# A change to a kernel

A Trainium2 kernel in raw Bass for eight cores. Each change is traced through the code before it is run; then its result is given, and at the end why.

## The inputs

From the reference program:

~~~python
kernel_name = 'mk_macaron_d1_jaxref_1024_4acb8f'
def setup_inputs(seed: int = 0):
    np.random.seed(seed)
    _w = jnp.asarray
    def _L0_attn_setup():
        import jax, jax.numpy as jnp
        import numpy as np
        N_HEADS = 16
        key = jax.random.key(seed)
        k1, k2 = jax.random.split(key)
        B, N, D = (2, 2048, 1024)
        hidden_states = jax.random.normal(k1, (B, N, D), dtype=jnp.float32)
        std = 0.02 / np.sqrt(2.0 * 24 * D)
        queries_weight = jax.random.normal(k2, (D, D), dtype=jnp.float32) * std
        return {'hidden_states': hidden_states, 'queries_weight': queries_weight}
    _L0_attn_in = _L0_attn_setup()
    def _L0_ffn_setup():
        import jax, jax.numpy as jnp
        import numpy as np
        B, N, D = (4, 2048, 1024)
        SPARSITY = 0.01
        key = jax.random.key(seed)
        k1, k2, k3 = jax.random.split(key, 3)
        x = jax.random.normal(k1, (B, N, D), dtype=jnp.float32)
        spatial = jax.random.normal(k2, (D, D), dtype=jnp.float32) * 0.02
        freq = jnp.fft.fft(spatial, axis=-1)
        k = int(D * SPARSITY)
        mag = jnp.abs(freq)
        kth = jax.lax.top_k(mag, k)[0][:, -1:]
        w_sparse = jnp.where(mag >= kth, freq, 0.0 + 0j)
        bias = jax.random.normal(k3, (D,), dtype=jnp.float32) * 0.01
        return {'x': x, 'w_freq_real': jnp.real(w_sparse).astype(jnp.float32), 'w_freq_imag': jnp.imag(w_sparse).astype(jnp.float32), 'bias': bias}
    _L0_ffn_in = _L0_ffn_setup()
    _d = {
        "L0_attn_hidden_states": _L0_attn_in["hidden_states"],
        "L0_attn_queries_weight": _L0_attn_in["queries_weight"],
        "L0_ffn_w_freq_real": _L0_ffn_in["w_freq_real"],
        "L0_ffn_w_freq_imag": _L0_ffn_in["w_freq_imag"],
        "L0_ffn_bias": _L0_ffn_in["bias"],
    }
    _x0 = _d["L0_attn_hidden_states"]
    _d["L0_attn_hidden_states"] = jax.random.normal(jax.random.fold_in(jax.random.key(seed), 1), (8, 4096, 1024), dtype=_x0.dtype)
    del _x0
    return _d
~~~

## The kernel

This version passes the check below. Parts that the changes do not touch are left out, as marked.

~~~python
import contextlib
import numpy as np
import concourse.bass as bass
import concourse.mybir as mybir
from concourse.bass_utils import run_bass_kernel_spmd
F32 = mybir.dt.float32
F16 = mybir.dt.float16
F32R = mybir.dt.float32r
BF16 = mybir.dt.bfloat16
AF = mybir.ActivationFunctionType
ALU = mybir.AluOpType
AX = mybir.AxisListType
D = 1024
T = 4096
NG = T // 128
NP = NG // 2
NH = 16
EPS = 1e-5
SPL = 128.0
SPH = 80.0
WS = 256.0
QK = 1.0 / 512.0
VS = 8.0
VA = (1.0 - 1.0 / (VS * VS)) ** 0.5
TINY = 1e-36
NSLOT = 6
RING = [(1, 0), (1, 1)]
# ... lines 28 to 31 left out
RPOS = {item: i for i, item in enumerate(RING)}
BANKS = [0, 1, 4, 5, 2, 3, 6, 7]
GSLOT = {(0, 0): 0, (1, 0): 512, (1, 1): 1024, (0, 1): 1536}
def build_program():
    nc = bass.Bass("TRN2", target_bir_lowering=False)
    d_x = nc.dram_tensor("x", [T, D], F32, kind="ExternalInput")
    d_wq = nc.dram_tensor("wq", [D, D], F32, kind="ExternalInput")
    d_wra = nc.dram_tensor("wra", [512, D], F32, kind="ExternalInput")
    d_wrb = nc.dram_tensor("wrb", [512, D], F32, kind="ExternalInput")
    d_wia = nc.dram_tensor("wia", [512, D], F32, kind="ExternalInput")
    d_wib = nc.dram_tensor("wib", [512, D], F32, kind="ExternalInput")
    d_row0 = nc.dram_tensor("row0", [1, 2 * D], F32, kind="ExternalInput")
    d_bias = nc.dram_tensor("bias", [D], F32, kind="ExternalInput")
    d_tab = nc.dram_tensor("tab", [D, 512], F32, kind="ExternalInput")
    d_mask = nc.dram_tensor("mask128", [128, 128], F32, kind="ExternalInput")
    d_id = nc.dram_tensor("ident", [128, 128], F32, kind="ExternalInput")
    d_out = nc.dram_tensor("out", [T, D], F32, kind="ExternalOutput")
    with contextlib.ExitStack() as S0:
        E0 = S0.enter_context
        with contextlib.ExitStack() as S2:
            ps_all = S2.enter_context(nc.psum_tensor("ps_all", [128, 4096], F32))
        ps_T = E0(nc.psum_tensor("ps_T", [128, 1024], F32))
        ps_A = [E0(nc.psum_tensor("ps_A0", [128, 1024], F32)),
                E0(nc.psum_tensor("ps_A1", [128, 1024], F32))]
        ps_S = E0(nc.psum_tensor("ps_S", [128, 512], F32))
        ps_B = E0(nc.psum_tensor("ps_B", [128, 512], F32))
        def sem(name):
            return E0(nc.semaphore(name))
# ... lines 60 to 77 left out
        m_v = sem("m_v")
# ... lines 79 to 87 left out
        m_qq = sem("m_qq")
        m_qx = sem("m_qx")
        m_qy = sem("m_qy")
        m_dsm = sem("m_dsm")
        m_dbias = sem("m_dbias")
        m_bh = sem("m_bh")
        m_sz = sem("m_sz")
        m_dx = [sem("m_dx%d" % i) for i in range(NSLOT)]
        m_do = [sem("m_do%d" % i) for i in range(NSLOT)]
        m_bn = {k: sem("m_bn%d" % k) for k in (1, 2, 3)}
        m_mv = {k: sem("m_mv%d" % k) for k in (1, 2, 3)}
        m_ve = {k: sem("m_ve%d" % k) for k in (1, 2, 3)}
        m_rs = {k: sem("m_rs%d" % k) for k in (1, 2, 3)}
# ... lines 101 to 103 left out
        m_pu = {k: sem("m_pu%d" % k) for k in (1, 2, 3)}
        m_pv = {k: sem("m_pv%d" % k) for k in (1, 2, 3)}
        m_vu = sem("m_vu")
        m_vv = sem("m_vv")
        m_f = {k: sem("m_f%d" % k) for k in (1, 3)}
        m_e = {k: sem("m_e%d" % k) for k in (1, 2, 3)}
# ... lines 110 to 113 left out
        m_px = sem("m_px")
        m_py = sem("m_py")
# ... lines 116 to 120 left out
        m_su = sem("m_su")
        m_sv = sem("m_sv")
        m_o = sem("m_o")
        m_mu = {k: sem("m_mu%d" % k) for k in (2, 3)}
        s_ones = E0(nc.sbuf_tensor("s_ones", [128, 128], F32))
        smask = E0(nc.sbuf_tensor("smask", [128, 128], F32))
        sid = E0(nc.sbuf_tensor("sid", [128, 128], F32))
        gq = E0(nc.sbuf_tensor("gq", [128, 16], F32))
        sexp = E0(nc.sbuf_tensor("sexp", [128, 2], F32))
        snv = E0(nc.sbuf_tensor("snv", [128, 2], F32))
        scal = E0(nc.sbuf_tensor("scal", [128, 12], F32))
        bnst = {k: [E0(nc.sbuf_tensor("bnst%d%d" % (k, j), [128, 12], F32)) for j in range(2)]
                for k in (1, 2, 3)}
        mv = {k: [E0(nc.sbuf_tensor("mv%d%d" % (k, j), [128, 4], F32)) for j in range(2)]
              for k in (1, 2, 3)}
        rstd = {k: [E0(nc.sbuf_tensor("rstd%d%d" % (k, j), [128, 2], F32)) for j in range(2)]
                for k in (1, 2, 3)}
        with contextlib.ExitStack() as S1:
            E1 = S1.enter_context
            tst = E1(nc.sbuf_tensor("tst", [128, 4096], F32))
            fold = E1(nc.sbuf_tensor("fold", [128, 2048], F32))
            gf = E1(nc.sbuf_tensor("gf", [128, 2048], F32))
            tU = E1(nc.sbuf_tensor("tU", [128, 4096], F32R))
            tV = E1(nc.sbuf_tensor("tV", [128, 4096], F32R))
            gX = E1(nc.sbuf_tensor("gX", [128, 8192], F32R))
            gY = E1(nc.sbuf_tensor("gY", [128, 8192], F32R))
            with contextlib.ExitStack() as S4:
                row0 = S4.enter_context(nc.sbuf_tensor("row0_sb", [1, 2048], F32))
            uX = [E1(nc.sbuf_tensor("uX0", [128, 4096], F32R))]
            uY = [E1(nc.sbuf_tensor("uY0", [128, 4096], F32R))]
            with contextlib.ExitStack() as S4:
                E4 = S4.enter_context
                wst = [E4(nc.sbuf_tensor("wst0", [128, 4096], F32)),
                       E4(nc.sbuf_tensor("wst1", [128, 4096], F32))]
            uX.append(E1(nc.sbuf_tensor("uX1", [128, 4096], F32R)))
            uY.append(E1(nc.sbuf_tensor("uY1", [128, 4096], F32R)))
            junk = E1(nc.sbuf_tensor("junk", [128, 2048], F32))
        nA = [E0(nc.sbuf_tensor("nA%d" % j, [128, 1024], F32)) for j in range(2)]
        R = [E0(nc.sbuf_tensor("R%d" % j, [128, 1024], F32)) for j in range(2)]
        with contextlib.ExitStack() as S1:
            wqA = S1.enter_context(nc.sbuf_tensor("wqA", [128, 4096], F32))
        R += [E0(nc.sbuf_tensor("R%d" % j, [128, 1024], F32)) for j in range(2, NSLOT)]
        with contextlib.ExitStack() as S1:
            wqB = S1.enter_context(nc.sbuf_tensor("wqB", [128, 4096], F32))
        qU = E0(nc.sbuf_tensor("qU", [128, 2048], F16))
        qV = E0(nc.sbuf_tensor("qV", [128, 2048], F16))
        E0(nc.sbuf_tensor("pad5", [128, 1024], F32))
        qX = E0(nc.sbuf_tensor("qX", [128, 2048], F16))
        qY = E0(nc.sbuf_tensor("qY", [128, 2048], F16))
        sX = [E0(nc.sbuf_tensor("sX%d" % j, [128, 2048], F16)) for j in range(2)]
        sY = [E0(nc.sbuf_tensor("sY0", [128, 2048], F16))]
        with contextlib.ExitStack() as S1:
            vc = S1.enter_context(nc.sbuf_tensor("vc", [128, 1024], F32))
        sY.append(E0(nc.sbuf_tensor("sY1", [128, 2048], F16)))
        wMX = E0(nc.sbuf_tensor("wMX", [128, 8192], F16))
        with contextlib.ExitStack() as S1:
            vt = S1.enter_context(nc.sbuf_tensor("vt", [128, 2048], F32))
        vU = [E0(nc.sbuf_tensor("vU%d" % j, [128, 1024], F16)) for j in range(2)]
        vV = [E0(nc.sbuf_tensor("vV%d" % j, [128, 1024], F16)) for j in range(2)]
        sU = [E0(nc.sbuf_tensor("sU0", [128, 1024], F16))]
        sV = [E0(nc.sbuf_tensor("sV0", [128, 1024], F16))]
        wMY = E0(nc.sbuf_tensor("wMY", [128, 8192], F16))
        with contextlib.ExitStack() as S1:
            mst = [S1.enter_context(nc.sbuf_tensor("mst%d" % j, [128, 2048], F32))
                   for j in range(2)]
        sM = [E0(nc.sbuf_tensor("sM%d" % j, [128, 1024], F32)) for j in range(2)]
        n2 = [E0(nc.sbuf_tensor("n2%d" % j, [128, 1024], F32)) for j in range(2)]
        wQX = E0(nc.sbuf_tensor("wQX", [128, 8192], F16))
        sU.append(E0(nc.sbuf_tensor("sU1", [128, 1024], F16)))
        sV.append(E0(nc.sbuf_tensor("sV1", [128, 1024], F16)))
        E0(nc.sbuf_tensor("pad2", [128, 3072], F32))
        wQY = E0(nc.sbuf_tensor("wQY", [128, 8192], F16))
        pU = [E0(nc.sbuf_tensor("pU%d" % j, [128, 1024], F16)) for j in range(2)]
        E0(nc.sbuf_tensor("pad3", [128, 1024], F32))
        pV = [E0(nc.sbuf_tensor("pV%d" % j, [128, 1024], F16)) for j in range(2)]
        E0(nc.sbuf_tensor("pad4", [128, 1024], F32))
        pU.append(E0(nc.sbuf_tensor("pU2", [128, 1024], F16)))
        pV.append(E0(nc.sbuf_tensor("pV2", [128, 1024], F16)))
        sqj = E0(nc.sbuf_tensor("sqj", [128, 1024], F32))
        sbias = E0(nc.sbuf_tensor("sbias", [128, 1024], F32))
        block = E0(nc.Block())
        def tile128(buf, ob, j):
            return buf[:, 1024 * ob + 128 * j:1024 * ob + 128 * (j + 1)]
        def qbank(P, half):
            return 1 - half if P == NP - 1 else half
        def bank(i):
            return ps_all[:, 512 * i:512 * (i + 1)]
        def wqsrc(j):
            return (wqB if j < 4 else wqA)[:, 1024 * (j % 4):1024 * (j % 4 + 1)]
        def sc_(m, i):
            return scal[:, 6 * m + i:6 * m + i + 1]
        def sy_load(sy, g):
            sy.dma_start(R[g % NSLOT][:, :], d_x[128 * g:128 * (g + 1), :]
                         ).then_inc(m_dx[g % NSLOT], 16)
        @block.sync
        def _(sy):
            for t in range(4):
                if t >= 2:
                    sy.wait_ge(m_fold, 2 * (t - 1))
                for n, src_ in enumerate((d_wra, d_wrb, d_wia, d_wib)):
                    sy.dma_start(wst[t % 2][:, 1024 * n:1024 * (n + 1)],
                                 src_[128 * t:128 * (t + 1), :]
                                 ).then_inc((m_dwr if n < 2 else m_dwi)[t % 2], 16)
                if t == 0:
                    sy.dma_start(row0[:, :], d_row0.ap()).then_inc(m_drow, 16)
                if t < 2:
                    sy.dma_start(tst[:, 2048 * t:2048 * (t + 1)].rearrange("p (t a) -> p t a", a=512),
                                 d_tab[512 * t:512 * (t + 1), :].rearrange("(t p) a -> p t a", p=128)
                                 ).then_inc(m_dtab[t], 16)
            sy.dma_start(smask[:, :], d_mask.ap()).then_inc(m_dsm, 16)
            sy.dma_start(sid[:, :], d_id.ap()).then_inc(m_dsm, 16)
            sy.dma_start(sbias[:, :], d_bias.ap().unsqueeze(0).broadcast_to([128, D])
                         ).then_inc(m_dbias, 16)
            sy.wait_ge(m_tu, 2)
            sy.wait_ge(m_tv, 2)
            for g in range(2):
                sy_load(sy, g)
            sy.wait_ge(m_gx, 8)
            sy.wait_ge(m_gy, 8)
            sy.wait_ge(m_gq, 4)
            for h in range(2):
                if h:
                    sy.wait_ge(m_qq, 4)
                for j in range(4):
                    r0 = 512 * h + 128 * j
                    sy.dma_start(wqA[:, 1024 * j:1024 * (j + 1)], d_wq[r0:r0 + 128, :]
                                 ).then_inc(m_dq[h], 16)
            sy.wait_ge(m_v, 4)
            for j in range(4):
                sy.dma_start(wqB[:, 1024 * j:1024 * (j + 1)], d_wq[128 * j:128 * (j + 1), :]
                             ).then_inc(m_dq[2], 16)
            sy.wait_ge(m_qx, 4)
            sy.wait_ge(m_qy, 4)
            for g in range(2, NSLOT):
                sy_load(sy, g)
            for g in range(NG - 1):
                sy.wait_ge(m_e[3], g + 1)
                sy.dma_start(d_out[128 * g:128 * (g + 1), :], R[g % NSLOT][:, :]
                             ).then_inc(m_do[g % NSLOT], 16)
                if g + NSLOT < NG:
                    sy.wait_ge(m_do[g % NSLOT], 16 * (g // NSLOT + 1))
                    sy_load(sy, g + NSLOT)
            for h in range(2):
                sy.wait_ge(m_eh, h + 1)
                sy.dma_start(d_out[128 * (NG - 1):T, 512 * h:512 * (h + 1)],
                             R[(NG - 1) % NSLOT][:, 512 * h:512 * (h + 1)]
                             ).then_inc(m_doh, 16)
            for s in range(NSLOT):
                sy.wait_ge(m_do[s], 16 * len(range(s, NG - 1, NSLOT)))
            sy.wait_ge(m_doh, 32)
            sy.wait_ge(m_dsm, 32)
            sy.wait_ge(m_dbias, 16)
        def gp_scales(gp, m, undo):
            gp.wait_ge(m_nv, m + 1)
            gp.tensor_scalar(sc_(m, 5), snv[:, m:m + 1], TINY, None,
                             op0=ALU.add).then_inc(m_sc[m], 1)
            gp.wait_ge(m_sc[m], 1)
            gp.tensor_tensor(sc_(m, 0), sc_(m, 5), sexp[:, 0:1], op=ALU.pow).then_inc(m_sc[m], 1)
            gp.tensor_tensor(sc_(m, 1), sc_(m, 5), sexp[:, 1:2], op=ALU.pow).then_inc(m_sc[m], 1)
            gp.wait_ge(m_sc[m], 3)
            gp.tensor_scalar(sc_(m, 2), sc_(m, 0), WS * (SPH - 1.0), None,
                             op0=ALU.mult).then_inc(m_sc[m], 1)
            gp.tensor_scalar(sc_(m, 3), sc_(m, 0), WS * SPH, None,
                             op0=ALU.mult).then_inc(m_sc[m], 1)
            gp.tensor_scalar(sc_(m, 4), sc_(m, 1), undo / WS, None,
                             op0=ALU.mult).then_inc(m_sc[m], 1)
        def gp_rstd(gp, k, g):
            gp.wait_ge(m_mv[k], g + 1)
            if g >= 2:
                gp.wait_ge(m_n[k], g - 1)
            r2 = rstd[k][g % 2]
            if k == 1:
                gp.tensor_scalar(r2[:, 0:1], mv[k][g % 2][:, 1:2], EPS, None,
                                 op0=ALU.add).then_inc(m_ve[k], 1)
            else:
                vs2 = VS * VS if k == 2 else 1.0
                gp.tensor_scalar(r2[:, 0:1], mv[k][g % 2][:, 3:4], 1.0 / D / vs2, EPS / vs2,
                                 op0=ALU.mult, op1=ALU.add).then_inc(m_ve[k], 1)
            gp.wait_ge(m_ve[k], g + 1)
            gp.tensor_tensor(r2[:, 1:2], r2[:, 0:1], sexp[:, 0:1], op=ALU.pow).then_inc(m_rs[k], 1)
        def gp_bias(gp, k, g):
            r = R[g % NSLOT]
            gp.wait_ge(m_n[k], g + 1)
            gp.tensor_tensor(r[:, :], r[:, :], sbias[:, :], op=ALU.add).then_inc(m_b[k], 1)
        @block.gpsimd
        def _(gp):
            gp.memset(s_ones[:, :], 1.0).then_inc(m_ones, 1)
            gp.memset(sexp[:, 0:1], -0.5).then_inc(m_exp, 1)
            gp.memset(sexp[:, 1:2], 0.5).then_inc(m_exp, 1)
            gp.wait_ge(m_exp, 2)
            gp_rstd(gp, 1, 0)
            gp_rstd(gp, 1, 1)
            gp_scales(gp, 0, 0.5)
            gp.wait_ge(m_bh, 1)
            gp.wait_ge(m_my, 2)
            gp_bias(gp, 1, 0)
            gp.wait_ge(m_my, 4)
            gp_bias(gp, 1, 1)
            gp_scales(gp, 1, 1.0 / QK)
            gp.wait_ge(m_v, 4)
            for j in range(2):
                gp.memset(sU[j][:, :], 0.0).then_inc(m_sz, 1)
                gp.memset(sV[j][:, :], 0.0).then_inc(m_sz, 1)
            gp_rstd(gp, 2, 0)
            for P in range(NP):
                a, b, a1, b1, a2, b2 = [2 * P - 2 + i for i in range(6)]
                gp_rstd(gp, 2, b1)
                if P < NP - 1:
                    gp_rstd(gp, 1, a2)
                if P:
                    gp.wait_ge(m_n[2], b1 + 1)
                    gp_bias(gp, 3, b)
                if P < NP - 1:
                    gp_rstd(gp, 1, b2)
                    gp.wait_ge(m_n[1], b2 + 1)
                    gp_bias(gp, 1, a2)
                    gp_bias(gp, 1, b2)
                gp_rstd(gp, 3, a1)
                if P < NP - 1:
                    gp_rstd(gp, 2, a2)
                    gp.wait_ge(m_n[2], a2 + 1)
                gp_bias(gp, 3, a1)
                gp_rstd(gp, 3, b1)
            gp_bias(gp, 3, NG - 1)
        def pe_transpose(pe, k, g, src):
            pe.wait_ge(m_n[k], g + 1)
            for i in range(8):
                last = pe.matmul(ps_T[:, 128 * i:128 * (i + 1)], src[:, 128 * i:128 * (i + 1)],
                                 sid[:, :], is_transpose=True,
                                 start=(i % 4 == 0), stop=(i % 4 == 3))
            last.then_inc(m_t[k], 1)
        def pe_t_read(pe, k, g):
            pe.wait_ge(m_pu[k], g + 1)
            pe.wait_ge(m_pv[k], g + 1)
        def pe_ffn(pe, k, g, a, parts):
            i = RPOS[k, g] % 3
            for part in parts:
                if part == 0:
                    pe.wait_ge(m_pu[k], g + 1)
                if part == 4:
                    pe.wait_ge(m_pv[k], g + 1)
                plane, w = ((pU[i], wMX), (pV[i], wMY))[part // 4]
                for kb in range(2 * (part % 4), 2 * (part % 4) + 2):
                    for h in range(2):
                        last = pe.matmul(ps_A[a][:, 512 * h:512 * (h + 1)],
                                         plane[:, 128 * kb:128 * (kb + 1)],
                                         w[:, 1024 * kb + 512 * h:1024 * kb + 512 * (h + 1)],
                                         start=(part == 0 and kb == 0),
                                         stop=(part == 7 and kb == 7))
                if part == 7:
                    last.then_inc(m_f[k], 1)
        def pe_ffn_halves(pe, g, a):
            i = RPOS[3, g] % 3
            pe.wait_ge(m_pu[3], g + 1)
            for h in range(2):
                for n, (plane, w) in enumerate(((pU[i], wMX), (pV[i], wMY))):
                    if n == 1 and h == 0:
                        pe.wait_ge(m_pv[3], g + 1)
                    for kb in range(8):
                        last = pe.matmul(ps_A[a][:, 512 * h:512 * (h + 1)],
                                         plane[:, 128 * kb:128 * (kb + 1)],
                                         w[:, 1024 * kb + 512 * h:1024 * kb + 512 * (h + 1)],
                                         start=(n == 0 and kb == 0), stop=(n == 1 and kb == 7))
                last.then_inc(m_fh, 1)
        def pe_first(pe, g, blocks, opens):
            if opens:
                pe.wait_ge(m_pu[1], g + 1)
            for n, (plane, w) in enumerate(((pU[g], wMX), (pV[g], wMY))):
                if opens and n:
                    pe.wait_ge(m_pv[1], g + 1)
                for kb in blocks:
                    for h in range(2):
# ... lines 393 to 397 left out
            if not opens:
                last.then_inc(m_f[1], 1)
        def pe_query(pe, P, blocks):
            for ob in blocks:
# ... lines 402 to 408 left out
                if ob % 2:
                    last.then_inc(m_q, 1)
        def pe_score(pe, g, w):
            P, j = g // 2, g % 2
            dst = ps_T
            pe.wait_ge(m_px, 4 * P + 2 * w + 2)
            pe.wait_ge(m_py, 4 * P + 2 * w + 2)
            for p in range(4 * w, 4 * w + 4):
                t0 = 256 * p + 128 * j
                for n, (kk, qq) in enumerate(((qU, qX), (qV, qY))):
                    for half in range(2):
                        c0 = 512 * half + 128 * (p % 4)
                        rows = slice(64 * half, 64 * half + 64)
                        last = pe.matmul(dst[:, c0:c0 + 128], kk[rows, t0:t0 + 128],
                                         qq[rows, t0:t0 + 128],
                                         start=(p % 4 == 0 and n == 0), stop=(p % 4 == 3 and n == 1),
                                         tile_position=(64 * half, 0), skip_group_check=True)
            last.then_inc(m_s, 1)
        def pe_state(pe, g):
            pe.wait_ge(m_vu, g + 1)
            pe.wait_ge(m_vv, g + 1)
            if g:
                pe.wait_ge(m_su, 2 * g)
                pe.wait_ge(m_sv, 2 * g)
            for p in range(NH // 2):
                for n, v in enumerate((vU[g % 2], vV[g % 2])):
                    for half in range(2):
                        h = 2 * p + half
                        last = pe.matmul(ps_S[64 * half:64 * half + 64, 64 * p:64 * p + 64],
                                         v[:, 64 * h:64 * h + 64], v[:, 64 * h:64 * h + 64],
                                         start=(g == 0 and p == 0 and n == 0), stop=True,
                                         skip_group_check=not (g == 0 and h == 0 and n == 0),
                                         tile_position=(0, 64 * half))
            last.then_inc(m_st, 1)
        def pe_value(pe, g, w):
            j = g % 2
            if g or w:
                pe.wait_ge(m_e[2], 2 * g + w)
            if g:
                pe.wait_ge(m_su, 2 * g)
                pe.wait_ge(m_sv, 2 * g)
                for p in range(4 * w, 4 * w + 4):
                    t0 = 256 * p + 128 * j
                    for n, (qq, ss) in enumerate(((qX, sU[j]), (qY, sV[j]))):
                        pe.matmul(ps_B[:, 128 * (p % 4):128 * (p % 4 + 1)], qq[:, t0:t0 + 128],
                                  ss[:, 128 * p:128 * (p + 1)],
                                  start=(p % 4 == 0 and n == 0), stop=False,
                                  skip_group_check=True)
            pe.wait_ge(m_vv, g + 1)
            pe.wait_ge(m_ay, 4 * (g // 2) + 2 * w + j + 1)
            for p in range(4 * w, 4 * w + 4):
                for half in range(2):
                    h = 2 * p + half
                    c0 = 1024 * w + 512 * half + 128 * (p % 4)
                    for n, (aa, vv) in enumerate(((sX, vU), (sY, vV))):
                        last = pe.matmul(ps_B[:, 64 * (h % 8):64 * (h % 8) + 64],
                                         aa[j][:, c0:c0 + 128],
                                         vv[j][:, 64 * h:64 * h + 64],
                                         start=(g == 0 and h % 8 == 0 and n == 0),
                                         stop=(h % 8 == 7 and n == 1), skip_group_check=True)
            last.then_inc(m_o, 1)
        @block.tensor
        def _(pe):
            for t in range(4):
                y, m = t // 2, t % 2
                pe.wait_ge(m_tu, y + 1)
                pe.wait_ge(m_tv, y + 1)
                for i, b in enumerate(BANKS):
# ... lines 477 to 490 left out
                    if m == 1:
                        last.then_inc(m_u, 1)
            for at in range(4):
                if at >= 2:
# ... lines 495 to 536 left out
            for P in range(NP - 1):
# ... lines 538 to 567 left out
                if P:
                    pe.wait_ge(m_e[3], b + 1)
                else:
                    pe_t_read(pe, 1, a2)
                    pe_transpose(pe, 1, b2, nA[1])
                    pe.wait_ge(m_e[1], b1 + 1)
                pe_query(pe, P, (4,))
                pe_t_read(pe, 1, b2)
# ... lines 576 to 589 left out
                pe_value(pe, a1, 1)
                pe_ffn(pe, 1, a2, 0, range(6, 8))
                pe_state(pe, b1)
                pe_value(pe, b1, 0)
                pe.wait_ge(m_px, 4 * P + 4)
                pe.wait_ge(m_py, 4 * P + 4)
                pe_ffn(pe, 1, b2, 1, range(2))
                pe_value(pe, b1, 1)
                pe.wait_ge(m_ma, 4 * P + 4)
                pe_transpose(pe, 3, a1, nA[0])
                pe_ffn(pe, 1, b2, 1, range(2, 6))
                pe_t_read(pe, 3, a1)
                pe_transpose(pe, 2, a2, n2[0])
                pe_ffn(pe, 1, b2, 1, range(6, 8))
            P = NP - 1
            a, b, a1, b1 = [2 * P - 2 + i for i in range(4)]
            pe.wait_ge(m_e[1], a1 + 1)
            pe_ffn(pe, 3, a, 0, range(4))
            pe_t_read(pe, 2, a1)
            pe_transpose(pe, 3, b, nA[1])
# ... lines 610 to 613 left out
            pe_t_read(pe, 2, b1)
            pe.wait_ge(m_e[1], b1 + 1)
            pe_query(pe, P, (0, 1, 2, 3))
            pe.wait_ge(m_e[3], a + 1)
            pe_query(pe, P, (4,))
            pe_score(pe, a1, 0)
# ... lines 620 to 627 left out
            pe_ffn(pe, 3, b, 1, range(2, 4))
            pe_value(pe, a1, 0)
            pe.wait_ge(m_ma, 4 * P + 3)
            pe_score(pe, b1, 1)
            pe_ffn(pe, 3, b, 1, range(4, 6))
            pe_value(pe, a1, 1)
            pe_ffn(pe, 3, b, 1, (6,))
            pe_value(pe, b1, 0)
            pe_ffn(pe, 3, b, 1, (7,))
            pe_value(pe, b1, 1)
            pe.wait_ge(m_ma, 4 * P + 4)
            pe_transpose(pe, 3, a1, nA[0])
            pe.wait_ge(m_px, 4 * NP)
            pe.wait_ge(m_py, 4 * NP)
            pe_ffn(pe, 3, a1, 0, range(4))
            pe_t_read(pe, 3, a1)
            pe_transpose(pe, 3, b1, nA[1])
            pe_ffn(pe, 3, a1, 0, range(4, 8))
            pe.wait_ge(m_e[3], NG - 2)
            pe_ffn_halves(pe, b1, 1)
        def sc_round(se, k, g):
            se.wait_ge(m_t[k], g + 1)
            if k == 2:
# ... lines 651 to 658 left out
                se.activation(u3[:, :, q0:q0 + 128], t3, AF.Copy,
                              scale=1.0 / SPH).then_inc(m_pu[2], 1)
                if g >= 2:
                    se.wait_ge(m_o, 2 * (g - 1))
                se.activation(vU[g % 2][:, :], n2[g % 2][:, :], AF.Copy,
                              scale=VA / VS).then_inc(m_vu, 1)
                return
            i = RPOS[k, g]
            if i >= 3:
                kk, gg = RING[i - 3]
                se.wait_ge(m_f[kk], gg + 1)
            se.activation(pU[i % 3][:, :], ps_T[:, :], AF.Copy,
                          scale=1.0 / SPH).then_inc(m_pu[k], 1)
        def sc_query(se, P, b):
            se.wait_ge(m_q, 4 * P + b + 1)
            if P:
                se.wait_ge(m_o, 4 * P)
            se.activation(qX[:, 512 * b:512 * (b + 1)],
                          ps_A[qbank(P, b // 2)][:, 512 * (b % 2):512 * (b % 2 + 1)], AF.Copy,
                          scale=QK / VS * (SPH - 1.0)).then_inc(m_px, 1)
        def sc_score(se, g, w):
            n = 4 * (g // 2) + 2 * w + g % 2
            se.wait_ge(m_ma, n + 1)
            if g >= 2:
                se.wait_ge(m_o, 2 * (g - 1))
            se.activation(sX[g % 2][:, 1024 * w:1024 * (w + 1)], sM[n % 2][:, :], AF.Copy,
                          scale=VA / VS).then_inc(m_ax, 1)
        def sc_state(se, g):
            se.wait_ge(m_st, g + 1)
            if g:
                se.wait_ge(m_o, 2 * g)
            else:
                se.wait_ge(m_sz, 4)
            s4 = sU[(g + 1) % 2][:, :].rearrange("p (f h c) -> p f h c", h=2, c=64)
            for half in range(2):
                rows = slice(64 * half, 64 * half + 64)
                se.activation(s4[rows, :, half, :],
                              ps_S[rows, :].rearrange("p (f c) -> p f c", c=64),
                              AF.Copy, scale=1.0 / SPH).then_inc(m_su, 1)
        def sc_var(se, k, g):
            m = mv[k][g % 2]
            if g >= 2:
                se.wait_ge(m_n[k], g - 1)
            if k == 2:
                se.wait_ge(m_e[1], g + 1)
                se.activation(m[:, 2:3], m[:, 0:1], AF.Copy, scale=-1.0 / D).then_inc(m_mu[2], 1)
            else:
                se.wait_ge(m_e[2], 2 * g + 2)
                se.activation(sqj[:, 0:2], m[:, 0:2], AF.Copy, scale=-1.0 / D,
                              accum_out=m[:, 2:3]).then_inc(m_mu[3], 1)
            se.wait_ge(m_mu[k], g + 1)
            se.activation(sqj[:, :], R[g % NSLOT][:, :], AF.Square, bias=m[:, 2:3],
                          accum_out=m[:, 3:4]).then_inc(m_mv[k], 1)
        def sc_table(se, y):
            se.wait_ge(m_dtab[y], 16)
            se.activation(tU[:, 2048 * y:2048 * (y + 1)], tst[:, 2048 * y:2048 * (y + 1)],
                          AF.Copy, scale=1.0 / SPL).then_inc(m_tu, 1)
        def sc_spec(se, t):
            for n, (sem_g, count) in enumerate(((m_gc, 2 * t + 2), (m_gs, 2 * t + 3))):
                se.wait_ge(sem_g, count)
                se.activation(gX[:, 2048 * t + 1024 * n:2048 * t + 1024 * (n + 1)],
                              gf[:, 1024 * n:1024 * (n + 1)], AF.Copy,
                              scale=SPL - 1.0).then_inc(m_gx, 1)
        def sc_specsum(se, t):
            if t:
                se.wait_ge(m_gq, t)
            se.activation(junk[:, :], gf[:, :], AF.Square,
                          accum_out=gq[:, t:t + 1]).then_inc(m_gq, 1)
        def sc_u(se, x, steps):
            for i in steps:
                b = BANKS[i]
                se.wait_ge(m_u, 8 * x + i + 1)
                if x:
                    se.wait_ge(m_fold, 8)
                else:
                    se.wait_ge(m_gs, 3)
                se.activation(uX[x][:, 512 * b:512 * (b + 1)], bank(b), AF.Copy,
                              scale=SPL - 1.0).then_inc(m_ux, 1)
        def sc_qsum(se, j):
            if j:
                se.wait_ge(m_qq, j)
            se.activation(junk[:, 0:1024], wqA[:, 1024 * (j % 4):1024 * (j % 4 + 1)], AF.Square,
                          accum_out=gq[:, 8 + j:9 + j]).then_inc(m_qq, 1)
# ... lines 742 to 832 left out
        def ve_norm(ve, k, g, dst):
            ve.wait_ge(m_mv[k], g + 1)
            ve.wait_ge(m_rs[k], g + 1)
            m = mv[k][g % 2]
            if k == 1:
                ve.tensor_scalar(dst[:, :], R[g % NSLOT][:, :], m[:, 0:1],
                                 rstd[k][g % 2][:, 1:2], op0=ALU.subtract,
                                 op1=ALU.mult).then_inc(m_n[k], 1)
            else:
                ve.tensor_scalar(dst[:, :], R[g % NSLOT][:, :], m[:, 2:3],
                                 rstd[k][g % 2][:, 1:2], op0=ALU.add,
                                 op1=ALU.mult).then_inc(m_n[k], 1)
        def ve_rest(ve, k, g):
            ve.wait_ge(m_pu[k], g + 1)
            if k == 2:
                q0 = 128 * (g % 2)
                t3 = ps_T[:, :].rearrange("p (f q) -> p f q", q=128)
                u3 = qU[:, :].rearrange("p (f q) -> p f q", q=256)
                v3 = qV[:, :].rearrange("p (f q) -> p f q", q=256)
                ve.scalar_tensor_tensor(v3[:, :, q0:q0 + 128],
                                        u3[:, :, q0:q0 + 128], 1.0 - SPH, t3,
                                        op0=ALU.mult, op1=ALU.add).then_inc(m_pv[2], 1)
                return
            i = RPOS[k, g] % 3
            ve.scalar_tensor_tensor(pV[i][:, :], pU[i][:, :], 1.0 - SPH,
                                    ps_T[:, :], op0=ALU.mult,
                                    op1=ALU.add).then_inc(m_pv[k], 1)
        def ve_value(ve, g):
            ve.wait_ge(m_vu, g + 1)
            if g >= 2:
                ve.wait_ge(m_o, 2 * (g - 1))
            ve.scalar_tensor_tensor(vV[g % 2][:, :], vU[g % 2][:, :], -VS * VA,
                                    n2[g % 2][:, :], op0=ALU.mult,
                                    op1=ALU.add).then_inc(m_vv, 1)
        def ve_ffn(ve, k, g, a):
            r = R[g % NSLOT]
            ve.wait_ge(m_b[k], g + 1)
            ve.wait_ge(m_f[k], g + 1)
            if k == 1:
                if g >= 2:
                    ve.wait_ge(m_mu[2], g - 1)
                ve.scalar_tensor_tensor(r[:, :], ps_A[a][:, :], sc_(0, 4), r[:, :], op0=ALU.mult,
                                        op1=ALU.add, accum_out=mv[2][g % 2][:, 0:1]
                                        ).then_inc(m_e[1], 1)
            else:
                ve.scalar_tensor_tensor(r[:, :], ps_A[a][:, :], sc_(0, 4), r[:, :], op0=ALU.mult,
                                        op1=ALU.add).then_inc(m_e[3], 1)
        def ve_query(ve, P, b):
            ve.wait_ge(m_px, 4 * P + b + 1)
            ve.scalar_tensor_tensor(qY[:, 512 * b:512 * (b + 1)],
                                    ps_A[qbank(P, b // 2)][:, 512 * (b % 2):512 * (b % 2 + 1)],
                                    QK / VS * SPH,
                                    qX[:, 512 * b:512 * (b + 1)], op0=ALU.mult,
                                    op1=ALU.subtract).then_inc(m_py, 1)
        def ve_mask(ve, g, w):
            src = ps_T
            n = 4 * (g // 2) + 2 * w + g % 2
            ve.wait_ge(m_s, n + 1)
            if n >= 2:
                ve.wait_ge(m_ax, n - 1)
                ve.wait_ge(m_ay, n - 1)
            ve.tensor_tensor(sM[n % 2][:, :].rearrange("p (h q) -> p h q", q=128),
                             src[:, :].rearrange("p (h q) -> p h q", q=128),
                             smask[:, :].unsqueeze(1).broadcast_to([128, 8, 128]),
                             op=ALU.mult).then_inc(m_ma, 1)
        def ve_score(ve, g, w):
            n = 4 * (g // 2) + 2 * w + g % 2
            ve.wait_ge(m_ma, n + 1)
            ve.wait_ge(m_ax, n + 1)
            ve.scalar_tensor_tensor(sY[g % 2][:, 1024 * w:1024 * (w + 1)],
                                    sX[g % 2][:, 1024 * w:1024 * (w + 1)], -VS * VA,
                                    sM[n % 2][:, :], op0=ALU.mult,
                                    op1=ALU.add).then_inc(m_ay, 1)
        def ve_state(ve, g):
            u4 = sU[(g + 1) % 2][:, :].rearrange("p (f h c) -> p f h c", h=2, c=64)
            v4 = sV[(g + 1) % 2][:, :].rearrange("p (f h c) -> p f h c", h=2, c=64)
            for half in range(2):
                rows = slice(64 * half, 64 * half + 64)
                ve.wait_ge(m_su, 2 * g + half + 1)
                ve.scalar_tensor_tensor(v4[rows, :, half, :], u4[rows, :, half, :], 1.0 - SPH,
                                        ps_S[rows, :].rearrange("p (f c) -> p f c", c=64),
                                        op0=ALU.mult, op1=ALU.add).then_inc(m_sv, 1)
        def ve_att(ve, g, w):
            r = R[g % NSLOT][:, 512 * w:512 * (w + 1)]
            ve.wait_ge(m_o, 2 * g + w + 1)
            if g >= 2:
                ve.wait_ge(m_mu[3], g - 1)
            ve.scalar_tensor_tensor(r, ps_B[:, :], sc_(1, 4), r, op0=ALU.mult,
                                    op1=ALU.add, accum_out=mv[3][g % 2][:, w:w + 1]
                                    ).then_inc(m_e[2], 1)
        def ve_wq(ve, i):
            j = (4, 5, 6, 7, 0, 1, 2, 3)[i]
            ve.wait_ge(m_dq[2] if j < 4 else m_dq[1], 64)
            ve.wait_ge(m_qx, i + 1)
            ve.scalar_tensor_tensor(wQY[:, 1024 * j:1024 * (j + 1)], wqsrc(j), sc_(1, 3),
                                    wQX[:, 1024 * j:1024 * (j + 1)],
                                    op0=ALU.mult, op1=ALU.subtract).then_inc(m_qy, 1)
        def ve_pairs(ve, t):
            w = wst[t % 2]
# ... lines 932 to 936 left out
            ve.tensor_tensor(f3[:, :, 0, :], a3[:, 0, :, :], a3[:, 1, :, :],
                             op=ALU.add).then_inc(m_fold, 1)
            ve.wait_ge(m_dwi[t % 2], 32 * (t // 2 + 1))
            ve.tensor_tensor(f3[:, :, 1, :], a3[:, 2, :, :], a3[:, 3, :, :],
                             op=ALU.subtract).then_inc(m_fold, 1)
        def ve_fold(ve, t):
# ... lines 943 to 950 left out
            ve.tensor_tensor(g2[:, 0:2, 1:512], f2[:, 0:2, 1:512], f2[:, 2:4, 1:512],
                             op=ALU.add).then_inc(m_gc, 1)
            ve.tensor_copy(g2[:, 2:4, 0:1], f2[:, 1:3, 0:1]).then_inc(m_gs, 1)
            ve.tensor_tensor(g2[:, 2:4, 1:512], f2[:, 0:2, 1:512], f2[:, 2:4, 1:512],
# ... lines 955 to 961 left out
        def ve_table(ve, y):
            ve.wait_ge(m_tu, y + 1)
            ve.scalar_tensor_tensor(tV[:, 2048 * y:2048 * (y + 1)],
                                    tU[:, 2048 * y:2048 * (y + 1)].bitcast(F32), 1.0 - SPL,
                                    tst[:, 2048 * y:2048 * (y + 1)], op0=ALU.mult,
                                    op1=ALU.add).then_inc(m_tv, 1)
        def ve_grest(ve, t):
            for n in range(2):
                g0 = 2048 * t + 1024 * n
                ve.wait_ge(m_gx, 2 * t + n + 1)
                ve.scalar_tensor_tensor(gY[:, g0:g0 + 1024], gf[:, 1024 * n:1024 * (n + 1)], SPL,
                                        gX[:, g0:g0 + 1024].bitcast(F32),
                                        op0=ALU.mult, op1=ALU.subtract).then_inc(m_gy, 1)
# ... lines 975 to 982 left out
        def _(ve):
# ... lines 984 to 1048 left out
            for P in range(NP):
# ... lines 1050 to 1101 left out
                ve_score(ve, a1, 0)
                ve_mask(ve, b1, 0)
                ve_query(ve, P, 3)
                ve_score(ve, b1, 0)
                ve_mask(ve, a1, 1)
                ve_state(ve, a1)
                ve_att(ve, a1, 0)
                ve_score(ve, a1, 1)
                ve_mask(ve, b1, 1)
                ve_att(ve, a1, 1)
                ve_score(ve, b1, 1)
                if more:
                    ve_ffn(ve, 1, a2, 0)
                    ve_att(ve, b1, 0)
                    ve.wait_ge(m_t[1], a2 + 1)
                    ve_norm(ve, 3, a1, nA[0])
                    ve_state(ve, b1)
                    ve.wait_ge(m_t[2], a1 + 1)
                    ve_norm(ve, 2, a2, n2[0])
                    ve_att(ve, b1, 1)
                    ve_rest(ve, 3, a1)
                    ve.wait_ge(m_t[1], b2 + 1)
                    ve_norm(ve, 3, b1, nA[1])
                else:
                    ve_att(ve, b1, 0)
                    ve_norm(ve, 3, a1, nA[0])
                    ve_att(ve, b1, 1)
                    ve_ffn(ve, 3, b, 1)
                    ve_rest(ve, 3, a1)
                    ve_norm(ve, 3, b1, nA[1])
            ve_rest(ve, 3, NG - 1)
            ve_ffn(ve, 3, NG - 2, 0)
            ve.wait_ge(m_b[3], NG)
            for h in range(2):
                r = R[(NG - 1) % NSLOT][:, 512 * h:512 * (h + 1)]
                ve.wait_ge(m_fh, h + 1)
                ve.scalar_tensor_tensor(r, ps_A[1][:, 512 * h:512 * (h + 1)], sc_(0, 4), r,
                                        op0=ALU.mult, op1=ALU.add).then_inc(m_eh, 1)
    return nc
_DFT_CACHE = {}
# ... lines 1142 to 1144 left out
        rows = []
# ... lines 1146 to 1149 left out
        rows[0][0], rows[1][0] = 1.0, sign
# ... lines 1151 to 1164 left out
    kb = (D - ka) % D
    kb[0] = 512
# ... lines 1167 to 1189 left out
~~~

## The check

Each version is built for the chip and then run in the instruction-level simulator with its race detector on. The run must end, and the outputs must be finite and agree with the reference within bounds. A version can fail by a data race, a semaphore race, a deadlock, NaN or inf, wrong values, a read of memory that it has not written, or a refusal by the build. The simulator fills memory that was never written with NaN and refuses most reads of bytes that still belong to an earlier tile.

## Change 1, to the kernel above

~~~diff
--- before.py
+++ after.py
@@ -91,7 +91,6 @@
         m_dsm = sem("m_dsm")
         m_dbias = sem("m_dbias")
         m_bh = sem("m_bh")
-        m_sz = sem("m_sz")
         m_dx = [sem("m_dx%d" % i) for i in range(NSLOT)]
         m_do = [sem("m_do%d" % i) for i in range(NSLOT)]
         m_bn = {k: sem("m_bn%d" % k) for k in (1, 2, 3)}
@@ -177,8 +176,9 @@
             vt = S1.enter_context(nc.sbuf_tensor("vt", [128, 2048], F32))
         vU = [E0(nc.sbuf_tensor("vU%d" % j, [128, 1024], F16)) for j in range(2)]
         vV = [E0(nc.sbuf_tensor("vV%d" % j, [128, 1024], F16)) for j in range(2)]
-        sU = [E0(nc.sbuf_tensor("sU0", [128, 1024], F16))]
-        sV = [E0(nc.sbuf_tensor("sV0", [128, 1024], F16))]
+        sU = [E0(nc.sbuf_tensor("sU0", [128, 512], F16))]
+        sV = [E0(nc.sbuf_tensor("sV0", [128, 512], F16))]
+        E0(nc.sbuf_tensor("pad6", [128, 512], F32))
         wMY = E0(nc.sbuf_tensor("wMY", [128, 8192], F16))
         with contextlib.ExitStack() as S1:
             mst = [S1.enter_context(nc.sbuf_tensor("mst%d" % j, [128, 2048], F32))
@@ -186,9 +186,9 @@
         sM = [E0(nc.sbuf_tensor("sM%d" % j, [128, 1024], F32)) for j in range(2)]
         n2 = [E0(nc.sbuf_tensor("n2%d" % j, [128, 1024], F32)) for j in range(2)]
         wQX = E0(nc.sbuf_tensor("wQX", [128, 8192], F16))
-        sU.append(E0(nc.sbuf_tensor("sU1", [128, 1024], F16)))
-        sV.append(E0(nc.sbuf_tensor("sV1", [128, 1024], F16)))
-        E0(nc.sbuf_tensor("pad2", [128, 3072], F32))
+        sU.append(E0(nc.sbuf_tensor("sU1", [128, 512], F16)))
+        sV.append(E0(nc.sbuf_tensor("sV1", [128, 512], F16)))
+        E0(nc.sbuf_tensor("pad2", [128, 3584], F32))
         wQY = E0(nc.sbuf_tensor("wQY", [128, 8192], F16))
         pU = [E0(nc.sbuf_tensor("pU%d" % j, [128, 1024], F16)) for j in range(2)]
         E0(nc.sbuf_tensor("pad3", [128, 1024], F32))
@@ -203,6 +203,8 @@
             return buf[:, 1024 * ob + 128 * j:1024 * ob + 128 * (j + 1)]
         def qbank(P, half):
             return 1 - half if P == NP - 1 else half
+        def oddbank(g):
+            return qbank(g // 2, 1)
         def bank(i):
             return ps_all[:, 512 * i:512 * (i + 1)]
         def wqsrc(j):
@@ -317,10 +319,6 @@
             gp.wait_ge(m_my, 4)
             gp_bias(gp, 1, 1)
             gp_scales(gp, 1, 1.0 / QK)
-            gp.wait_ge(m_v, 4)
-            for j in range(2):
-                gp.memset(sU[j][:, :], 0.0).then_inc(m_sz, 1)
-                gp.memset(sV[j][:, :], 0.0).then_inc(m_sz, 1)
             gp_rstd(gp, 2, 0)
             for P in range(NP):
                 a, b, a1, b1, a2, b2 = [2 * P - 2 + i for i in range(6)]
@@ -369,6 +367,17 @@
                                          stop=(part == 7 and kb == 7))
                 if part == 7:
                     last.then_inc(m_f[k], 1)
+        def pe_ffn_half(pe, g, a, h, plane):
+            i = RPOS[1, g] % 3
+            pe.wait_ge((m_pu, m_pv)[plane][1], g + 1)
+            x, w = ((pU[i], wMX), (pV[i], wMY))[plane]
+            for kb in range(8):
+                last = pe.matmul(ps_A[a][:, 512 * h:512 * (h + 1)],
+                                 x[:, 128 * kb:128 * (kb + 1)],
+                                 w[:, 1024 * kb + 512 * h:1024 * kb + 512 * (h + 1)],
+                                 start=(plane == 0 and kb == 0), stop=(plane == 1 and kb == 7))
+            if h == 1 and plane == 1:
+                last.then_inc(m_f[1], 1)
         def pe_ffn_halves(pe, g, a):
             i = RPOS[3, g] % 3
             pe.wait_ge(m_pu[3], g + 1)
@@ -428,8 +437,8 @@
             pe.wait_ge(m_vu, g + 1)
             pe.wait_ge(m_vv, g + 1)
             if g:
-                pe.wait_ge(m_su, 2 * g)
-                pe.wait_ge(m_sv, 2 * g)
+                pe.wait_ge(m_su, g)
+                pe.wait_ge(m_sv, g)
             for p in range(NH // 2):
                 for n, v in enumerate((vU[g % 2], vV[g % 2])):
                     for half in range(2):
@@ -442,18 +451,24 @@
             last.then_inc(m_st, 1)
         def pe_value(pe, g, w):
             j = g % 2
-            if g or w:
-                pe.wait_ge(m_e[2], 2 * g + w)
+            dst = (ps_B, ps_A[oddbank(g)][:, 512:1024])
+            if w == 0:
+                pe.wait_ge(m_px, 4 * (g // 2) + 4)
+                pe.wait_ge(m_py, 4 * (g // 2) + 4)
+                if g:
+                    pe.wait_ge(m_e[2], 2 * g)
             if g:
-                pe.wait_ge(m_su, 2 * g)
-                pe.wait_ge(m_sv, 2 * g)
+                pe.wait_ge(m_su, g)
+                pe.wait_ge(m_sv, g)
                 for p in range(4 * w, 4 * w + 4):
                     t0 = 256 * p + 128 * j
                     for n, (qq, ss) in enumerate(((qX, sU[j]), (qY, sV[j]))):
-                        pe.matmul(ps_B[:, 128 * (p % 4):128 * (p % 4 + 1)], qq[:, t0:t0 + 128],
-                                  ss[:, 128 * p:128 * (p + 1)],
-                                  start=(p % 4 == 0 and n == 0), stop=False,
-                                  skip_group_check=True)
+                        for half in range(2):
+                            rows = slice(64 * half, 64 * half + 64)
+                            pe.matmul(dst[half][:, 64 * p:64 * p + 64], qq[rows, t0:t0 + 128],
+                                      ss[rows, 64 * p:64 * p + 64],
+                                      start=(p == 0 and n == 0), stop=False,
+                                      tile_position=(64 * half, 0), skip_group_check=True)
             pe.wait_ge(m_vv, g + 1)
             pe.wait_ge(m_ay, 4 * (g // 2) + 2 * w + j + 1)
             for p in range(4 * w, 4 * w + 4):
@@ -461,11 +476,11 @@
                     h = 2 * p + half
                     c0 = 1024 * w + 512 * half + 128 * (p % 4)
                     for n, (aa, vv) in enumerate(((sX, vU), (sY, vV))):
-                        last = pe.matmul(ps_B[:, 64 * (h % 8):64 * (h % 8) + 64],
+                        last = pe.matmul(dst[half][:, 64 * p:64 * p + 64],
                                          aa[j][:, c0:c0 + 128],
                                          vv[j][:, 64 * h:64 * h + 64],
-                                         start=(g == 0 and h % 8 == 0 and n == 0),
-                                         stop=(h % 8 == 7 and n == 1), skip_group_check=True)
+                                         start=(g == 0 and p == 0 and n == 0),
+                                         stop=(n == 1), skip_group_check=True)
             last.then_inc(m_o, 1)
         @block.tensor
         def _(pe):
@@ -593,14 +608,16 @@
                 pe_value(pe, b1, 0)
                 pe.wait_ge(m_px, 4 * P + 4)
                 pe.wait_ge(m_py, 4 * P + 4)
-                pe_ffn(pe, 1, b2, 1, range(2))
+                pe_ffn_half(pe, b2, 1, 0, 0)
                 pe_value(pe, b1, 1)
                 pe.wait_ge(m_ma, 4 * P + 4)
                 pe_transpose(pe, 3, a1, nA[0])
-                pe_ffn(pe, 1, b2, 1, range(2, 6))
+                pe_ffn_half(pe, b2, 1, 0, 1)
+                pe.wait_ge(m_e[2], 2 * b1 + 2)
+                pe_ffn_half(pe, b2, 1, 1, 0)
                 pe_t_read(pe, 3, a1)
                 pe_transpose(pe, 2, a2, n2[0])
-                pe_ffn(pe, 1, b2, 1, range(6, 8))
+                pe_ffn_half(pe, b2, 1, 1, 1)
             P = NP - 1
             a, b, a1, b1 = [2 * P - 2 + i for i in range(4)]
             pe.wait_ge(m_e[1], a1 + 1)
@@ -637,8 +654,7 @@
             pe_value(pe, b1, 1)
             pe.wait_ge(m_ma, 4 * P + 4)
             pe_transpose(pe, 3, a1, nA[0])
-            pe.wait_ge(m_px, 4 * NP)
-            pe.wait_ge(m_py, 4 * NP)
+            pe.wait_ge(m_e[2], 2 * b1 + 2)
             pe_ffn(pe, 3, a1, 0, range(4))
             pe_t_read(pe, 3, a1)
             pe_transpose(pe, 3, b1, nA[1])
@@ -687,14 +703,8 @@
             se.wait_ge(m_st, g + 1)
             if g:
                 se.wait_ge(m_o, 2 * g)
-            else:
-                se.wait_ge(m_sz, 4)
-            s4 = sU[(g + 1) % 2][:, :].rearrange("p (f h c) -> p f h c", h=2, c=64)
-            for half in range(2):
-                rows = slice(64 * half, 64 * half + 64)
-                se.activation(s4[rows, :, half, :],
-                              ps_S[rows, :].rearrange("p (f c) -> p f c", c=64),
-                              AF.Copy, scale=1.0 / SPH).then_inc(m_su, 1)
+            se.activation(sU[(g + 1) % 2][:, :], ps_S[:, :], AF.Copy,
+                          scale=1.0 / SPH).then_inc(m_su, 1)
         def sc_var(se, k, g):
             m = mv[k][g % 2]
             if g >= 2:
@@ -904,20 +914,18 @@
                                     sM[n % 2][:, :], op0=ALU.mult,
                                     op1=ALU.add).then_inc(m_ay, 1)
         def ve_state(ve, g):
-            u4 = sU[(g + 1) % 2][:, :].rearrange("p (f h c) -> p f h c", h=2, c=64)
-            v4 = sV[(g + 1) % 2][:, :].rearrange("p (f h c) -> p f h c", h=2, c=64)
-            for half in range(2):
-                rows = slice(64 * half, 64 * half + 64)
-                ve.wait_ge(m_su, 2 * g + half + 1)
-                ve.scalar_tensor_tensor(v4[rows, :, half, :], u4[rows, :, half, :], 1.0 - SPH,
-                                        ps_S[rows, :].rearrange("p (f c) -> p f c", c=64),
-                                        op0=ALU.mult, op1=ALU.add).then_inc(m_sv, 1)
+            ve.wait_ge(m_su, g + 1)
+            ve.scalar_tensor_tensor(sV[(g + 1) % 2][:, :], sU[(g + 1) % 2][:, :], 1.0 - SPH,
+                                    ps_S[:, :], op0=ALU.mult, op1=ALU.add).then_inc(m_sv, 1)
         def ve_att(ve, g, w):
-            r = R[g % NSLOT][:, 512 * w:512 * (w + 1)]
+            r = R[g % NSLOT][:, 512 * w:512 * (w + 1)].rearrange("q (p h c) -> q p h c", h=2, c=64)
+            b0 = 2 * oddbank(g) + 3
+            o4 = ps_all[:, 512 * b0:4096].rearrange("q (b p c) -> q p b c", p=8, c=64)
+            o4 = o4[:, 4 * w:4 * w + 4, ::7 - b0, :][:, :, ::-1, :]
             ve.wait_ge(m_o, 2 * g + w + 1)
             if g >= 2:
                 ve.wait_ge(m_mu[3], g - 1)
-            ve.scalar_tensor_tensor(r, ps_B[:, :], sc_(1, 4), r, op0=ALU.mult,
+            ve.scalar_tensor_tensor(r, o4, sc_(1, 4), r, op0=ALU.mult,
                                     op1=ALU.add, accum_out=mv[3][g % 2][:, w:w + 1]
                                     ).then_inc(m_e[2], 1)
         def ve_wq(ve, i):
~~~

### Trace

1. Hunks in order.
   - `m_sz` is dropped.
   - `sU`/`sV` shrink from 1024 to 512 F16 columns; `pad6` is added and `pad2` becomes 3584.
   - `oddbank(g)` is new.
   - The gpsimd memsets of `sU`/`sV` and their `m_v` wait go.
   - `pe_ffn_half` is new, on `ps_A[a]`, `m_pu`/`m_pv`, `m_f[1]`.
   - `pe_state` counts `m_su`/`m_sv` as g instead of 2g.
   - `pe_value` writes `ps_B` and the high half of `ps_A[oddbank]`, with changed waits and start flags.
   - In the main loop, `pe_ffn(b2)` is cut into halves with an `m_e[2]` wait.
   - In the tail, an `m_e[2]` wait replaces the px/py waits.
   - `sc_state`/`ve_state` become one instruction each; `ve_att` reads two banks through `ps_all`.

2. Space. Old `sU0`+`sV0` is 2048+2048 = 4096 bytes; new is 1024+1024+2048 = 4096. Old `sU1`+`sV1`+`pad2` is 2048+2048+12288 = 16384; new is 1024+1024+14336 = 16384. No later address moves.

3. Are zeros still needed in `sU`? Formerly a 128-row block held both heads block-diagonally. Now `qq[rows, ...]` meets `ss[rows, 64*p:64*p+64]`, 64 rows each, and `sc_state` writes all 128 rows and 512 columns. `pe_value` reads state only for g >= 1, after `m_su >= g`, which is `sc_state(g-1)` into `sU[g % 2]`. Every byte is written first. The dropped `m_v` wait guarded setup data in these addresses; the first writer is now `sc_state(0)`, behind `m_st`, which follows the setup matmuls on PE's ordered queue.

4. State counts. One increment per g: `pe_state(g)` needs g and `ve_state(g)` needs `m_su >= g+1`. `sc_state(g)` overwrites the buffer that `pe_value(g-1)` read, and waits `m_o >= 2g`, both windows of g-1. No other printed wait uses the old 2g scale.

5. Banks. In 2 KiB banks, `ps_T` is 0-1, `ps_A0` 2-3, `ps_A1` 4-5, `ps_S` 6, `ps_B` 7. `qbank(P,1)` is 1 for P < NP-1 and 0 for the last P, so the odd bank is 5, and 3 at the end. `b0 = 2*oddbank+3` gives 5 and 3. `ps_all[:, 512*b0:4096]` has 3 or 5 banks; `::7-b0` is `::2` or `::4`, picking b0 and 7; the reversal gives 7 then b0. Half 0 is `ps_B`, half 1 the odd bank, and `r` as (p h c) is head 8w+2p+h. The shape is [128,4,2,64] on both sides, with one PSUM tensor input, legal for the Vector engine. Whether the builder takes a reversed slice does not show. The bytes are written under `ps_B`/`ps_A` and read by address as `ps_all`.

6. Row tiles. State matmuls at `(0,0)` go to bank 7 and at `(64,0)` to the odd bank, so the two row tiles never share a bank here. The flag `start=(p == 0 and n == 0)` fires once per half at w=0. Window 1 uses columns 256-511 whose bits are then clear; it overwrites, then adds. The values come out right for g=0 and for later g.

7. Odd bank against query data and FFN. `pe_value(g,0)` waits for px and py at 4P+4, so query block 3 has been drained from it. VE performs `ve_query(P,3)` before `ve_att(a1,0)`, so that wait makes no printed cycle. `pe_ffn_half(b2,1,0,·)` touches bank 4 only; half 1 touches bank 5 after `m_e[2] >= 2*b1+2`. In the tail `pe_ffn(3,b,1)` is on banks 4-5 while the odd bank is 3, and `pe_ffn(3,a1,0)` comes after the new wait. `ve_att(b1,1)` follows `ve_norm(3,a1)` and `ve_norm(2,a2)`, none needing a PE instruction behind the new wait. `m_f[1]` is incremented once, at half 1 plane 1.

8. Window 1 against the read of window 0. The old code waited `m_e[2] >= 2g+w`, so (g,1) waited for `ve_att(g,0)`. The new code waits on `m_e[2]` only `if w == 0`. Do `ve_att(g,0)` and `pe_value(g,1)` share banks? The read is banks 7 and b0, columns 0-255; the matmuls of w=1 write columns `64*p` for p=4..7, 256-511, of the same two banks, on all 128 partitions. Bytes are disjoint, banks and quadrants are the same. The Trainium skill's PSUM page says a TensorE write and a VectorE read of one bank and quadrant collide even at disjoint columns, and are to be guarded by bank, not address.

9. Does another wait order them? Take P=1: a1=2, b1=3. For a1, the state matmuls of w=1 stand before the `m_ay` wait and need only `m_su, m_sv >= 2`, met by state 1. VE runs `ve_att(a1,0)` before `ve_score(a1,1)`, so `m_ay >= 7` would cover only the later value matmuls.
   For b1, `m_ay >= 4*1+2+1+1 = 8` comes from `ve_score(b1,1)`, which VE runs before `ve_ffn(1,a2,0)` and `ve_att(b1,0)`. It orders nothing with the read. Between `pe_value(b1,0)` and `(b1,1)` PE waits for px and py at 8, long met, and `m_pu[1]` for b2, which ACT raises from an earlier transpose. None follows `m_e[2] = 7`.

10. The same holds on the first trip: a1=0, b1=1, `pe_value(1,1)` needs `m_su, m_sv >= 1` and `m_ay >= 4`, while `ve_att(1,0)` raises `m_e[2]` to 3 later. In the tail, P=NP-1, `pe_value(b1,0)`, `pe_ffn` part 7 (four matmuls) and `pe_value(b1,1)` again have no wait on `ve_att(b1,0)`. So PE may write banks 7 and 5 (3 at the end) while VE reads them, on every pair.

11. Weighing. Space, zeros, counts, addressing and the FFN order close. The missing wait leaves a Tensor write and a Vector read of one bank unordered, from the first pair on. Values would be right in a model by bytes, and no deadlock appears, so the forecast is a PSUM bank conflict; the remaining chance is that the detector compares bytes only.

Verdict before the run: it fails with a data race (chance of passing: 35 in 100).

### Result

The version was refused by the build.

~~~text
AssertionError: scalar_tensor_tensor: in0 lowers to [[4096, 128], [64, 4], [-1024, 2], [1, 64]], which has 3 free dimensions of more than one element; the compiler back end takes at most two besides the partition dimension (contiguous dimensions merge: slice or rearrange the operand so that they do, or issue one scalar_tensor_tensor per outer index) (the compiler back end: "ScalarTensorTensor instruction requires 2D or 3D inputs")
  line 1182, in kernel: nc = build_program()
  line 990, in build_program: @block.vector
  line 1116, in _: ve_att(ve, a1, 0)
  line 928, in ve_att: ve.scalar_tensor_tensor(r, o4, sc_(1, 4), r, op0=ALU.mult,
~~~

## Trying a fix

The message says that `in0` of `scalar_tensor_tensor` has three free dimensions where two are allowed. `in0` is `o4` in `ve_att`, set off by the change's new slice: step 64 over four head pairs, -1024 over banks 7 and 5, 1 over 64 columns. None merge. Reordering only moves the third dimension to `r`. A repair must give one instruction per half; each operand then has at most two, but the window needs two sums, so four per group, while `mv[3]` has two columns before its mean. Separate `asum` tiles after `sbias` move no address. A semaphore chains the halves, so `m_e[2]` keeps its scale. Steps 8 to 10 also hold: only `if w == 0` guards the read of window 0, so the wait for `2 * g + w` returns.

~~~diff
--- before.py
+++ after.py
@@ -92,4 +92,5 @@
         m_dbias = sem("m_dbias")
         m_bh = sem("m_bh")
+        m_ea = sem("m_ea")
         m_dx = [sem("m_dx%d" % i) for i in range(NSLOT)]
         m_do = [sem("m_do%d" % i) for i in range(NSLOT)]
@@ -199,4 +200,5 @@
         sqj = E0(nc.sbuf_tensor("sqj", [128, 1024], F32))
         sbias = E0(nc.sbuf_tensor("sbias", [128, 1024], F32))
+        asum = [E0(nc.sbuf_tensor("asum%d" % j, [128, 4], F32)) for j in range(2)]
         block = E0(nc.Block())
         def tile128(buf, ob, j):
@@ -456,6 +458,6 @@
                 pe.wait_ge(m_px, 4 * (g // 2) + 4)
                 pe.wait_ge(m_py, 4 * (g // 2) + 4)
-                if g:
-                    pe.wait_ge(m_e[2], 2 * g)
+            if g or w:
+                pe.wait_ge(m_e[2], 2 * g + w)
             if g:
                 pe.wait_ge(m_su, g)
@@ -715,5 +717,5 @@
             else:
                 se.wait_ge(m_e[2], 2 * g + 2)
-                se.activation(sqj[:, 0:2], m[:, 0:2], AF.Copy, scale=-1.0 / D,
+                se.activation(sqj[:, 0:4], asum[g % 2][:, :], AF.Copy, scale=-1.0 / D,
                               accum_out=m[:, 2:3]).then_inc(m_mu[3], 1)
             se.wait_ge(m_mu[k], g + 1)
@@ -920,13 +922,18 @@
         def ve_att(ve, g, w):
             r = R[g % NSLOT][:, 512 * w:512 * (w + 1)].rearrange("q (p h c) -> q p h c", h=2, c=64)
-            b0 = 2 * oddbank(g) + 3
-            o4 = ps_all[:, 512 * b0:4096].rearrange("q (b p c) -> q p b c", p=8, c=64)
-            o4 = o4[:, 4 * w:4 * w + 4, ::7 - b0, :][:, :, ::-1, :]
+            src = (ps_B[:, 256 * w:256 * (w + 1)],
+                   ps_A[oddbank(g)][:, 512 + 256 * w:512 + 256 * (w + 1)])
             ve.wait_ge(m_o, 2 * g + w + 1)
             if g >= 2:
                 ve.wait_ge(m_mu[3], g - 1)
-            ve.scalar_tensor_tensor(r, o4, sc_(1, 4), r, op0=ALU.mult,
-                                    op1=ALU.add, accum_out=mv[3][g % 2][:, w:w + 1]
-                                    ).then_inc(m_e[2], 1)
+            for half in range(2):
+                if half:
+                    ve.wait_ge(m_ea, 2 * g + w + 1)
+                c = 2 * w + half
+                ve.scalar_tensor_tensor(r[:, :, half, :],
+                                        src[half].rearrange("q (p c) -> q p c", c=64),
+                                        sc_(1, 4), r[:, :, half, :], op0=ALU.mult,
+                                        op1=ALU.add, accum_out=asum[g % 2][:, c:c + 1]
+                                        ).then_inc(m_e[2] if half else m_ea, 1)
         def ve_wq(ve, i):
             j = (4, 5, 6, 7, 0, 1, 2, 3)[i]
~~~

Each half now reads 256 contiguous PSUM columns and addresses `r` with two free dimensions. `m_e[2]` still rises once per window, after both halves. The two `asum` tiles add 32 bytes at the end of about 206 KiB, and `m_ea` takes the place of the dropped semaphore. The returned wait stood at the same point before the change, so a deadlock is unlikely. The left-out orders and the row-tiled state matmuls remain the main risk. Chance of passing: 79 in 100.

The patched version passed the check.

The run confirms that the build takes the two calls and that the check passes; the patched version was not run on a chip. The patch cures the refusal. "A repair must give one instruction per half" is too strong as a reading of the message: it allows one per outer index, so one per head pair would also keep to two free dimensions. No run tested the returned `m_e[2]` wait or the `m_ea` wait alone.

## Why change 1 failed

The build's own message gives the deciding rule: a `scalar_tensor_tensor` operand may keep at most two free dimensions of more than one element once contiguous ones merge. Before the change `ve_att` read `ps_B[:, :]` and a 512-column slice of `R`, both contiguous, so each had one. Splitting the heads over two banks put the bank step between the head pair and the column, where it merges with neither.

On a chip. The build refuses this version, so no program exists and nothing reaches a chip.

The trace in hindsight. Step 5 went wrong. It wrote out "The shape is [128,4,2,64] on both sides" and called it "legal for the Vector engine", after checking only that one input lay in PSUM. It doubted the reversed slice but never counted free dimensions after merging. Printed `scalar_tensor_tensor` operands of the earlier kernel, such as `v4[rows, :, half, :]`, keep to two.

The fault of steps 8 to 10, `pe_value(g, 1)` writing a bank that `ve_att(g, 0)` reads, follows from the PSUM page's bank × quadrant rule, but no run tested it, since the build stopped first. Step 11 forecast it although a refusal precedes any schedule. Its statement that addressing closes rested on step 5 and dropped the doubt about the builder that step 5 had left open. The patched version does not have that fault: `pe.wait_ge(m_e[2], 2 * g + w)` holds window 1 until window 0 has been read.

To carry over. When a change gives an operand of `scalar_tensor_tensor` a new sliced or rearranged view, write each operand's step and count list, merge what is contiguous, and check that at most two free dimensions remain before studying schedules.
